# Prefetch of the first eight node tiles into the idle accumulator region for the first layer's row scaling, with the load and store schedule re-arranged around it

A Trainium2 kernel in raw Bass, reviewed for correctness before it was run.

## The reference

~~~python
import numpy as np
import jax
import jax.numpy as jnp
def _softmax(x, axis=-1):
    return jax.nn.softmax(x, axis=axis)
def _gelu(x):
    return jax.nn.gelu(x, approximate=True)
def _silu(x):
    return jax.nn.silu(x)
def _sigmoid(x):
    return jax.nn.sigmoid(x)
def _layernorm(x, axis=-1, eps=1e-05):
    m = jnp.mean(x, axis=axis, keepdims=True)
    v = jnp.var(x, axis=axis, keepdims=True)
    return (x - m) / jnp.sqrt(v + eps)
def _scatter_add(tgt, idx, src, axis=0):
    return tgt.at[idx].add(src)
def _segment_sum(src, seg, n):
    return jax.ops.segment_sum(src, seg, n)
kernel_name = 'mk_gnn_ffn_d1_gnn_r8_cf3b71'
def setup_inputs(seed: int=0):
    np.random.seed(seed)
    _w = jnp.asarray
    def _rec_inputs():
        import jax
        import jax.numpy as jnp
        _gk = jax.random.key(seed)
        x = -0.0002117 + 1 * jax.random.normal(jax.random.fold_in(_gk, 1), (12500, 256), jnp.float32)
        _s = jax.random.randint(jax.random.fold_in(_gk, 2), (100000,), 0, 12500, jnp.int32)
        _d = jax.random.randint(jax.random.fold_in(_gk, 3), (100000,), 0, 12500, jnp.int32)
        _loop = jnp.arange(12500, dtype=jnp.int32)
        src = jnp.concatenate([_s, _d, _loop])
        dst = jnp.concatenate([_d, _s, _loop])
        _o = jnp.argsort(dst, stable=True)
        src = src[_o]
        dst = dst[_o]
        return (x, src, dst)
    x, src, dst = _rec_inputs()
    def _L0_gnn_setup():
        import jax, jax.numpy as jnp
        import numpy as np
        N_NODES = 12500
        N_EDGES = 200000
        IN_CH = 256
        OUT_CH = 256
        BN_EPS = 1e-05
        def gcn_conv(x, W, b, src, dst, n_nodes):
            loop = jnp.arange(n_nodes)
            s = jnp.concatenate([src, loop])
            d = jnp.concatenate([dst, loop])
            ones = jnp.ones(s.shape[0], dtype=x.dtype)
            deg = jax.ops.segment_sum(ones, d, num_segments=n_nodes)
            dinv = jnp.where(deg > 0, jax.lax.rsqrt(deg), 0.0)
            norm = dinv[s] * dinv[d]
            xw = x @ W
            msg = xw[s] * norm[:, None]
            out = jax.ops.segment_sum(msg, d, num_segments=n_nodes)
            return out + b
        def batch_norm(x, gamma, beta):
            mean = jnp.mean(x, axis=0)
            var = jnp.mean(jnp.square(x - mean), axis=0)
            return (x - mean) * jax.lax.rsqrt(var + BN_EPS) * gamma + beta
        key = jax.random.key(seed)
        ks = jax.random.split(key, 8)
        x = jax.random.normal(ks[0], (N_NODES, IN_CH), dtype=jnp.float32)
        edge_index = jax.random.randint(ks[1], (2, N_EDGES), 0, N_NODES, dtype=jnp.int32)
        s1 = 1.0 / np.sqrt(IN_CH)
        s2 = 1.0 / np.sqrt(OUT_CH)
        W1 = jax.random.uniform(ks[2], (IN_CH, OUT_CH), jnp.float32, -s1, s1)
        b1 = jnp.zeros((OUT_CH,), jnp.float32)
        W2 = jax.random.uniform(ks[3], (OUT_CH, OUT_CH), jnp.float32, -s2, s2)
        b2 = jnp.zeros((OUT_CH,), jnp.float32)
        gamma1 = jnp.ones((OUT_CH,), jnp.float32)
        beta1 = jnp.zeros((OUT_CH,), jnp.float32)
        gamma2 = jnp.ones((OUT_CH,), jnp.float32)
        beta2 = jnp.zeros((OUT_CH,), jnp.float32)
        return {'x': x, 'edge_index': edge_index, 'W1': W1, 'b1': b1, 'W2': W2, 'b2': b2, 'gamma1': gamma1, 'beta1': beta1, 'gamma2': gamma2, 'beta2': beta2}
    _L0_gnn_all = _L0_gnn_setup()
    _L0_gnn_in = {k: v for k, v in _L0_gnn_all.items() if k in ('W1', 'b1', 'W2', 'b2', 'gamma1', 'beta1', 'gamma2', 'beta2')}
    del _L0_gnn_all
    def _L0_ffn_setup():
        import jax, jax.numpy as jnp
        import numpy as np
        E, D, H, TOP_K = (6, 256, 256, 2)
        ROUTER_H = D // 2
        key = jax.random.key(seed)
        ks = jax.random.split(key, 12)
        s = 1.0 / np.sqrt(D)
        sh = 1.0 / np.sqrt(H)
        sr = 1.0 / np.sqrt(ROUTER_H)
        return {'features': jax.random.normal(ks[0], (8, 512, D), dtype=jnp.float32), 'router_w1': jax.random.uniform(ks[1], (D, ROUTER_H), jnp.float32, -s, s), 'router_b1': jnp.zeros((ROUTER_H,), jnp.float32), 'router_w2': jax.random.uniform(ks[2], (ROUTER_H, E), jnp.float32, -sr, sr), 'router_b2': jnp.zeros((E,), jnp.float32), 'expert_w1': jax.random.uniform(ks[3], (E, D, H), jnp.float32, -s, s), 'expert_b1': jnp.zeros((E, H), jnp.float32), 'expert_w2': jax.random.uniform(ks[4], (E, H, H), jnp.float32, -sh, sh), 'expert_b2': jnp.zeros((E, H), jnp.float32), 'expert_w3': jax.random.uniform(ks[5], (E, H, D), jnp.float32, -sh, sh), 'expert_b3': jnp.zeros((E, D), jnp.float32)}
    _L0_ffn_all = _L0_ffn_setup()
    _L0_ffn_in = {k: v for k, v in _L0_ffn_all.items() if k in ('router_w1', 'router_b1', 'router_w2', 'router_b2', 'expert_w1', 'expert_b1', 'expert_w2', 'expert_b2', 'expert_w3', 'expert_b3')}
    del _L0_ffn_all
    return {'x': x, 'src': src, 'dst': dst, 'L0_gnn_W1': _L0_gnn_in['W1'], 'L0_gnn_b1': _L0_gnn_in['b1'], 'L0_gnn_W2': _L0_gnn_in['W2'], 'L0_gnn_b2': _L0_gnn_in['b2'], 'L0_gnn_gamma1': _L0_gnn_in['gamma1'], 'L0_gnn_beta1': _L0_gnn_in['beta1'], 'L0_gnn_gamma2': _L0_gnn_in['gamma2'], 'L0_gnn_beta2': _L0_gnn_in['beta2'], 'L0_ffn_router_w1': _L0_ffn_in['router_w1'], 'L0_ffn_router_b1': _L0_ffn_in['router_b1'], 'L0_ffn_router_w2': _L0_ffn_in['router_w2'], 'L0_ffn_router_b2': _L0_ffn_in['router_b2'], 'L0_ffn_expert_w1': _L0_ffn_in['expert_w1'], 'L0_ffn_expert_b1': _L0_ffn_in['expert_b1'], 'L0_ffn_expert_w2': _L0_ffn_in['expert_w2'], 'L0_ffn_expert_b2': _L0_ffn_in['expert_b2'], 'L0_ffn_expert_w3': _L0_ffn_in['expert_w3'], 'L0_ffn_expert_b3': _L0_ffn_in['expert_b3']}
def reference(x, src, dst, L0_gnn_W1, L0_gnn_b1, L0_gnn_W2, L0_gnn_b2, L0_gnn_gamma1, L0_gnn_beta1, L0_gnn_gamma2, L0_gnn_beta2, L0_ffn_router_w1, L0_ffn_router_b1, L0_ffn_router_w2, L0_ffn_router_b2, L0_ffn_expert_w1, L0_ffn_expert_b1, L0_ffn_expert_w2, L0_ffn_expert_b2, L0_ffn_expert_w3, L0_ffn_expert_b3):
    import jax
    import jax.numpy as jnp
    def _L0_gnn_ref(x, edge_index, W1, b1, W2, b2, gamma1, beta1, gamma2, beta2):
        import jax, jax.numpy as jnp
        import numpy as np
        N_NODES = 12500
        N_EDGES = 200000
        IN_CH = 256
        OUT_CH = 256
        BN_EPS = 1e-05
        def gcn_conv(x, W, b, src, dst, n_nodes):
            loop = jnp.arange(n_nodes)
            s = jnp.concatenate([src, loop])
            d = jnp.concatenate([dst, loop])
            ones = jnp.ones(s.shape[0], dtype=x.dtype)
            deg = jax.ops.segment_sum(ones, d, num_segments=n_nodes)
            dinv = jnp.where(deg > 0, jax.lax.rsqrt(deg), 0.0)
            norm = dinv[s] * dinv[d]
            xw = x @ W
            msg = xw[s] * norm[:, None]
            out = jax.ops.segment_sum(msg, d, num_segments=n_nodes)
            return out + b
        def batch_norm(x, gamma, beta):
            mean = jnp.mean(x, axis=0)
            var = jnp.mean(jnp.square(x - mean), axis=0)
            return (x - mean) * jax.lax.rsqrt(var + BN_EPS) * gamma + beta
        src, dst = (edge_index[0], edge_index[1])
        identity = x
        out = gcn_conv(x, W1, b1, src, dst, N_NODES)
        out = jax.nn.relu(batch_norm(out, gamma1, beta1))
        out = gcn_conv(out, W2, b2, src, dst, N_NODES)
        out = batch_norm(out, gamma2, beta2)
        out = jax.nn.relu(out + identity)
        return out
    def _L0_ffn_ref(features, router_w1, router_b1, router_w2, router_b2, expert_w1, expert_b1, expert_w2, expert_b2, expert_w3, expert_b3):
        import jax, jax.numpy as jnp
        import numpy as np
        E, D, H, TOP_K = (6, 256, 256, 2)
        ROUTER_H = D // 2
        rh = jax.nn.relu(features @ router_w1 + router_b1)
        expert_logits = jax.nn.softmax(rh @ router_w2 + router_b2, axis=-1)
        top_w, top_i = jax.lax.top_k(expert_logits, TOP_K)
        routing_weights = jax.nn.softmax(top_w, axis=-1)
        h1 = jax.nn.relu(jnp.einsum('bsd,edh->bseh', features, expert_w1) + expert_b1)
        h2 = jax.nn.relu(jnp.einsum('bseh,ehf->bsef', h1, expert_w2) + expert_b2)
        expert_out = jnp.einsum('bsef,efo->bseo', h2, expert_w3) + expert_b3
        sel = jnp.take_along_axis(expert_out, top_i[:, :, :, None], axis=2)
        combined = jnp.sum(sel * routing_weights[..., None], axis=2)
        return combined
    edge_index = jnp.stack([src, dst])
    x = x + _L0_gnn_ref(_layernorm(x, axis=-1), edge_index, L0_gnn_W1, L0_gnn_b1, L0_gnn_W2, L0_gnn_b2, L0_gnn_gamma1, L0_gnn_beta1, L0_gnn_gamma2, L0_gnn_beta2)
    x = x + _L0_ffn_ref(_layernorm(x, axis=-1)[None], L0_ffn_router_w1, L0_ffn_router_b1, L0_ffn_router_w2, L0_ffn_router_b2, L0_ffn_expert_w1, L0_ffn_expert_b1, L0_ffn_expert_w2, L0_ffn_expert_b2, L0_ffn_expert_w3, L0_ffn_expert_b3)[0]
    return x
_drawn_inputs = setup_inputs
def setup_inputs(seed=0):
    import zlib
    import numpy as np
    out = dict(_drawn_inputs(seed))
    spreads = {'L0_gnn_b1': (0.0, 0.8),
     'L0_gnn_b2': (0.0, 0.8),
     'L0_gnn_gamma1': (1.0, 0.2),
     'L0_gnn_beta1': (0.0, 0.1),
     'L0_gnn_gamma2': (1.0, 0.2),
     'L0_gnn_beta2': (0.0, 0.1),
     'L0_ffn_router_b1': (0.0, 0.363),
     'L0_ffn_router_b2': (0.0, 0.1),
     'L0_ffn_expert_b1': (0.0, 0.8),
     'L0_ffn_expert_b2': (0.0, 0.497),
     'L0_ffn_expert_b3': (0.0, 0.1)}
    factors = {}
    for name, (base, spread) in spreads.items():
        noise = np.random.default_rng([zlib.crc32(name.encode()), seed]).standard_normal(out[name].shape)
        drawn = base * np.exp(spread * noise) if base else spread * noise
        out[name] = jnp.asarray(drawn.astype(out[name].dtype))
    for name, factor in factors.items():
        out[name] = (out[name] * factor).astype(out[name].dtype)
    return out
~~~

## The kernel before

This version passed the check below.

Parts that the change does not touch are left out, as marked.

~~~python
from contextlib import ExitStack
import numpy as np
import concourse.bass as bass
from concourse import mybir
F32 = mybir.dt.float32
BF16 = mybir.dt.bfloat16
I32 = mybir.dt.int32
U32 = mybir.dt.uint32
ALU = mybir.AluOpType
ACT = mybir.ActivationFunctionType
AX = mybir.AxisListType
RMAX = bass.bass_isa.ReduceOp.max
RADD = bass.bass_isa.ReduceOp.add
P = 128
RB = 112
BPC = 4
CH = RB * BPC
EC = P
CPG = 8
GE = EC * CPG
WIN = 128
GWIN = 256
DCH = 16
TB = 2
TOK = P * TB
RING = 4
SLOTS = RING * CPG
STAGE = 16
QUAD = 4
STAGE_BUFS = 4
BIG = float(1 << 20)
EPS = 1e-5
def sizes(n_nodes, n_edges):
# ... lines 34 to 39 left out
    return n_chunks, n_groups, n_tables, stride
def wait(eng, sem, value):
    if not isinstance(value, int) or value > 0:
        eng.wait_ge(sem, value)
def hold(eng):
    eng.nop(nofuse=True)
class Chain:
    def __init__(self, eng, sem):
        self.eng, self.sem, self.base, self.n = eng, sem, 0, 0
    def begin(self, base):
        self.base, self.n = base, 0
    def step(self, instruction):
        self.n += 1
        instruction.then_inc(self.sem, 1)
        self.eng.wait_ge(self.sem, self.base + self.n)
def gnn_moe(nc, N, E, x, src, dst, W1, b1, W2, b2, gamma1, beta1, gamma2, beta2,
            rw1, rb1, rw2, rb2, ew1, eb1, ew2, eb2, ew3, eb3, out):
    D = x.shape[1]
    KH = D // P
    NX = ew1.shape[0]
    NCH, NG, NT, STRIDE = sizes(N, E)
    STRIDES = NG // STRIDE
    NPAD = NCH * CH
    NBLK = NCH * BPC
    NW = -(-NPAD // GWIN)
    WIDTH = max(NPAD, NW * GWIN)
    WMAX = NPAD - WIN
    TG = min(NT * P, NG + 16)
    TAIL = N - (NCH - 1) * CH
    PAIRS = NCH // 2
    LOW = P // 4
    NHI = NPAD // LOW
    HALF = NHI // 2
    DSTEPS = NG * CPG // DCH
    DBUF, DBASE = 4, 2
    HWIN = 12
    NBASE = DSTEPS // DBASE
    LEAD = 2
    TABLE_BANKS = NT * GE // 512
    BASE_GROUPS = NG // NBASE
    LATE = 4 * min(2, NCH // 12, WIDTH // (4 * BPC * (D + 9)))
    EARLY = NCH - LATE
    ROW = D + 4 + NX + 1
    ROW += ROW % 2
    XR = NPAD + TOK
    SLOPE, MARGIN = 0.98 * N * GE / E, CH // 8
    def line(n):
        return min(float(WMAX), SLOPE * n - MARGIN)
    CATCH = min(g for g in range(STRIDES) if line(g * STRIDE + LEAD) >= (g + 1) * CH)
    NEAR_END = min(n for n in range(NG + 1) if n == NG or line(n) >= (STRIDES + 1) * CH)
    DUOS = [(a, b) for a in range(NX) for b in range(a + 1, NX)]
    NDUO = len(DUOS)
    ON_ACT = (NDUO + 1) // 2
    TILES = (NPAD + NDUO * (TOK - 1)) // TOK
    assert 3 < CATCH < STRIDES - 1 and NCH == STRIDES + 2 and NEAR_END <= NG - LEAD
    assert all(line(g * STRIDE + LEAD) >= (g + (g >= CATCH)) * CH for g in range(STRIDES))
    assert D == 256 and 3 <= STRIDES <= NCH + 1 and PAIRS >= 4 and NPAD % P == 0 and NHI % 4 == 0 and HALF <= GWIN and DSTEPS % DBUF == 0 and 0 < LATE and NCH % 4 == 0 and WIDTH >= LATE * BPC * (D + 9) + 3 * BPC * D and LATE < EARLY // 2 and HALF >= 2 * HWIN and NHI // 4 <= P and NHI + HWIN <= 512 and DSTEPS >= 4 and NBLK <= P and 2 * TABLE_BANKS <= 8 and NG % RING == 0 and (NG * CPG) % (STAGE * STAGE_BUFS) == 0 and 0 < TAIL <= CH and rw1.shape[1] == P and TILES <= P and NX <= 8 and KH * TOK <= 512 and TB * D <= 512
    t_dram = [nc.dram_tensor(f"messages_{n}", (NPAD, D), F32, kind="Internal").ap() for n in (1, 2)]
    routed = nc.dram_tensor("routed_rows", (NDUO * XR + TOK, ROW), F32, kind="Internal").ap()
    w_dram = nc.dram_tensor("window_starts", (NT * P,), I32, kind="Internal").ap()
    dinv_dram = nc.dram_tensor("dinv_row", (NPAD,), F32, kind="Internal").ap()
    with ExitStack() as ctx:
        def sb(name, shape, dt=F32):
            return ctx.enter_context(nc.sbuf_tensor(name, shape, dt))
        def sem(name):
            return ctx.enter_context(nc.semaphore(name))
        def sems(name, n):
            return [sem(f"{name}{i}") for i in range(n)]
        acc = sb("acc", [P, KH, WIDTH])
        spare = sb("spare", [P, WIDTH])
        tables = sb("tables", [P, 2 * max(TG * CPG, KH * 2 * CH)])
        relT = tables[:, 0:TG * CPG]
        srcT = tables[:, TG * CPG:2 * TG * CPG]
        ring = sb("ring", [P, 2 * BPC * ROW + KH * CH])
        z_mem = sb("z_mem", [P, KH * CH])
        rows_mem = sb("rows_mem", [P, 4 * BPC * D])
# ... lines 116 to 122 left out
        relk = sb("relk", [P, CPG])
        wrow = sb("wrow", [1, NT * P], I32)
        bnst = sb("bnst", [P, KH, NCH, 6])
        ln_part = sb("ln_part", [RB, 3, BPC])
# ... lines 127 to 130 left out
        dn = sb("dn", [NBLK, RB])
        wlo = sb("wlo", [P, NT])
        whi = sb("whi", [P, NT])
        w_int = sb("w_int", [P, NT], I32)
        flags = sb("flags", [P, 4])
        bad_int = sb("bad_int", [P, 1], I32)
# ... lines 137 to 140 left out
        ps = ctx.enter_context(nc.psum_tensor("ps", [P, 8, 512], F32))
        accflat = acc[:, :, :].rearrange("p k n -> p (k n)")
        TE = NT * GE
        dst_i = accflat[:, 0:TE].bitcast(I32).rearrange("p (t e) -> p t e", t=NT)
        src_i = accflat[:, TE:2 * TE].bitcast(I32).rearrange("p (t e) -> p t e", t=NT)
        dst_f = accflat[:, 2 * TE:3 * TE].rearrange("p (t e) -> p t e", t=NT)
        src_f = accflat[:, 3 * TE:4 * TE].rearrange("p (t e) -> p t e", t=NT)
        tmp_f = accflat[:, 4 * TE:5 * TE].rearrange("p (t e) -> p t e", t=NT)
        iota_i = accflat[:, 5 * TE:5 * TE + GWIN].bitcast(I32)
        lent = [5 * TE + GWIN]
        def lend(n_bytes):
            a = accflat[:, lent[0]:lent[0] + n_bytes // 4]
            lent[0] += n_bytes // 4
            assert lent[0] <= KH * WIDTH
            return a
        group_i, group_f, group_lo = lend(4 * NT).bitcast(I32), lend(4 * NT), lend(4 * NT)
        dstT_i, digit_i = lend(4 * TG * CPG).bitcast(I32), lend(4 * TG * CPG).bitcast(I32)
        loT, hiT = lend(2 * TG * CPG).bitcast(BF16), lend(2 * TG * CPG).bitcast(BF16)
        hrT, hfT = lend(2 * TG * CPG).bitcast(BF16), lend(4 * TG * CPG)
        highT = [hiT, hrT]
        w_all, base_i, base_f = lend(4 * NT * P).bitcast(I32), lend(4 * NBASE).bitcast(I32), lend(4 * NBASE)
        zeros_bf = lend(2 * P).bitcast(BF16)
        deg_check, deg_bad = lend(16), lend(4).bitcast(I32)
# ... lines 164 to 168 left out
        src3 = srcT.bitcast(I32).rearrange("p (g j) -> p g j", j=CPG)
        srcidx = srcT.bitcast(I32)
        dg = ring[0:NHI // 4, 0:P]
        counted_in = ring[0:LOW, P:P + NHI]
        slots = spare[:, 0:SLOTS * D].rearrange("p (s f) -> p s f", s=SLOTS)
        onehot_mem = spare[:, SLOTS * D:SLOTS * D + CPG * GWIN]
        onehot = onehot_mem.rearrange("p (u j w) -> p u j w", u=2, j=CPG)
        onehot_gen = onehot_mem.rearrange("p (j w) -> p j w", j=CPG)
        dinv_all = spare[:, 0:NPAD]
        dinv_at = SLOTS * D + CPG * GWIN
        dinv_now, dinv_last = spare[:, dinv_at:dinv_at + CH], [spare[:, dinv_at + n * CH:dinv_at + (n + 1) * CH] for n in (1, 2)]
        lin_tmps = [rbuf[:, u, :, :].rearrange("p b f -> p (b f)")[:, 0:KH * CH].rearrange("p (k n) -> p k n", k=KH) for u in range(2)]
        y_row = [mem[0:RB, n * BPC * D:(n + 1) * BPC * D].rearrange("p (b f) -> p b f", b=BPC)
                 for mem in (ring, rows_mem) for n in range(2)]
        v_row = [buf[0:RB, u, :, :] for buf in (xbuf, rbuf) for u in range(2)]
        LATE_BLOCKS = LATE * BPC
        x_late = spare[0:RB, 0:LATE_BLOCKS * D].rearrange("p (b f) -> p b f", f=D)
        st_late = spare[0:RB, LATE_BLOCKS * D:LATE_BLOCKS * (D + 6)].rearrange("p (b s) -> p b s", s=6)
        sum_late, dif_late, m2_late = [spare[0:RB, LATE_BLOCKS * (D + n):LATE_BLOCKS * (D + n + 1)] for n in (6, 7, 8)]
        v_early = [mem[0:RB, at:at + BPC * D].rearrange("p (b f) -> p b f", b=BPC)
                   for mem, at in [(spare, LATE_BLOCKS * (D + 9) + n * BPC * D) for n in range(3)] + [(ring, 0)]]
        def v_rows_of(t, q):
            return v_early[q] if not isinstance(t, int) or t < EARLY else x_late[:, (t - EARLY) * BPC:(t - EARLY + 1) * BPC, :]
        def in_rows(eng, body):
            for t in range(4):
                body(t, t)
            with eng.Fori(1, EARLY // 4) as i:
                for q in range(4):
                    body(i * 4 + q, q)
            for t in range(EARLY, NCH):
                body(t, t % 4)
        class Region:
            def __init__(self, mem, start=0):
                self.mem, self.at = mem, start
            def take(self, parts, *shape):
                n = int(np.prod(shape))
                a = self.mem[0:parts, self.at:self.at + n]
                self.at += n
                assert self.at <= self.mem.shape[1]
                if len(shape) == 1:
                    return a
                names = "abcd"[:len(shape)]
                return a.rearrange(f"p ({' '.join(names)}) -> p {' '.join(names)}", **dict(zip(names, shape)))
        ln_bias = ln_tmp[:, 1, :]
        B2 = 2 * BPC
        EA, EB = 2 * KH * D + 2 * KH + 1, KH * D + D
        old_dinv = Region(spare)
        x_in = [[xbuf[0:RB, 0, :, :], xbuf[0:RB, 1, :, :]], [old_dinv.take(RB, BPC, D) for _ in range(2)]]
# ... lines 217 to 237 left out
        XBUFS = len(xrow)
        X_ID, X_BEST, X_SHIFT, X_RSTD = [slice(D + n, D + n + 1) for n in range(4)]
        X_LOGITS, X_NEXT, X_EXPS = slice(D + 4, D + 4 + NX), slice(D + 4 + NX, D + 5 + NX), slice(D + 4, D + 5 + NX)
# ... lines 241 to 247 left out
        WX_CHUNKS = min(NCH, -(-NX * (EA + EB) // CH))
# ... lines 249 to 265 left out
        RANKS = 128
# ... lines 267 to 316 left out
        NCONST = 2 + 6
        NROUTER, NEXPERT = 4, 4 * NX + 2 * KH
        GATHERS = NG * CPG
        DINV_FREE = dinv_at // CH
        DINV_PARTS = [(0, 4), (4, DINV_FREE), (DINV_FREE, NCH)]
        DINV_WAITS = [0, 4, 4]
        PER_ROUND = RING * CPG // STAGE
        STAGES = PER_ROUND * (NG // RING) + 3
        L1, L2 = 0, 1
        def nodes(ap, t):
            return ap[bass.ds(t * CH, CH), :].rearrange("(b p) f -> p b f", p=RB)
        def in_pairs(eng, body, last=PAIRS):
            for u in range(2):
                body(u, u)
# ... lines 331 to 334 left out
        def turned_rows(q):
            return ps[0:RB, 2 * q:2 * q + 2, :].rearrange("p a (b f) -> p (a b) f", b=2)
        def in_fours(eng, body, first=0, last=NCH):
            for t in range(first, 4):
                body(t, t % 4)
# ... lines 340 to 343 left out
            for t in range(max(NCH - 4, 4), last):
                body(t, t % 4)
        def strides(eng, fours, finish, begin=None):
            per = STRIDE // RING
            assert per == 2
# ... lines 349 to 387 left out
        fill_flat = fill.rearrange("p b f -> p (b f)")
        def fill_region(eng, e):
            tail = eng.value_load(tail_int[0:1, e:e + 1], min_val=e * XR, max_val=e * XR + NPAD)
            eng.dma_start(routed[bass.ds(tail, TOK), :].rearrange(whole, b=TB), fill_flat).then_inc(filled, 16)
        def routing(eng, body):
            for i in range(-1, PAIRS):
                body(i, i % XBUFS, i + 1 < PAIRS, i + 2 < PAIRS)
        def tiles(eng, body):
            for u in range(2):
                body(u, u, TILES > u + 1, TILES > u + 2)
            last = (TILES - 2) // 2
            if last > 1:
                with eng.Fori(1, last) as i:
                    for u in range(2):
                        body(i * 2 + u, u, True, True)
            for s in range(2 * last, TILES):
                body(s, s % 2, TILES > s + 1, TILES > s + 2)
        def each_tile(eng, body):
            in_pairs(eng, body, TILES // 2)
            if TILES % 2:
                body(TILES - 1, 0)
        block = ctx.enter_context(nc.Block())
        @block.sync
        def _(sp):
            sp.dma_start(dst_i, dst.rearrange("(t q e) -> q t e", q=P, e=GE)).then_inc(edges_in, 16)
            sp.dma_start(src_i, src.rearrange("(t q e) -> q t e", q=P, e=GE)).then_inc(edges_in, 16)
            for n, w in enumerate((W1, W2)):
                sp.dma_start(wconv[:, n, :, :], w.rearrange("(k p) n -> p k n", p=P)).then_inc(consts_in, 16)
            with nc.allow_non_contiguous_dma(reason="small vectors, one feature a partition"):
                for n, v in enumerate((b1, gamma1, beta1, b2, gamma2, beta2)):
                    sp.dma_start(vec[:, n, :], v.rearrange("(k p) -> p k", p=P)).then_inc(consts_in, 16)
            sp.wait_ge(w_ready, 1)
            with nc.allow_non_contiguous_dma(reason="one window start a partition"):
                sp.dma_start(w_dram.rearrange("(t q) -> q t", q=P), w_int[:, :]).then_inc(w_row, 16)
            sp.wait_ge(w_row, 16)
            sp.dma_start(wrow[:, :], w_dram.rearrange("(o n) -> o n", o=1)).then_inc(w_row, 16)
            sp.dma_start(w_all, w_dram.rearrange("(o n) -> o n", o=1).to_broadcast([P, NT * P])).then_inc(w_row, 16)
            def stat_load(t, u):
                wait(sp, stats_done, t - 1)
                sp.dma_start(xbuf[0:RB, u, :, :], nodes(x, t)).then_inc(stat_x_in[u], 16)
            def late_load(n):
                sp.dma_start(x_late[:, bass.ds(n * BPC, BPC), :], nodes(x, EARLY + n)).then_inc(late_in, 16)
            for u in range(2):
                stat_load(u, u)
            with sp.Fori(1, LATE + 1) as i:
                for u in range(2):
                    stat_load(i * 2 + u, u)
                late_load(i - 1)
            if LATE + 1 < EARLY // 2:
                with sp.Fori(LATE + 1, EARLY // 2) as i:
                    for u in range(2):
                        stat_load(i * 2 + u, u)
            sp.wait_ge(dinv_ready, 1)
            sp.dma_start(dinv_dram.rearrange("(h l) -> h l", l=P), dg[:, :]).then_inc(dn_in, 16)
            sp.wait_ge(dn_in, 16)
            sp.dma_start(dn[:, :], dinv_dram.rearrange("(n p) -> n p", p=RB)).then_inc(dn_in, 16)
            sp.wait_ge(stats_done, EARLY)
            def v_load(t, q):
                wait(sp, v_ready, t - 3)
                sp.dma_start(v_row[q], nodes(x, t)).then_inc(x_in_sem[q], 16)
            def v_store(t, q):
                sp.wait_ge(v_ready, t + 1)
                sp.dma_start(nodes(t_dram[0], t), v_rows_of(t, q)).then_inc(stored[q], 16)
            for q in range(4):
                v_load(q, q)
            with sp.Fori(1, EARLY // 4) as i:
                for q in range(4):
                    v_store(i * 4 + q - 4, q)
                    v_load(i * 4 + q, q)
            for t in range(EARLY - 4, NCH):
                v_store(t, t % 4)
            for q in range(4):
                sp.wait_ge(stored[q], 16 * (NCH // 4))
            dinv_row = dinv_dram.rearrange("(o n) -> o n", o=1)
            def dinv_load(run):
                def load(out, t, done):
                    sp.dma_start(out, dinv_row[:, bass.ds(t * CH, CH)].to_broadcast([P, CH])).then_inc(done, 16)
                for n in range(2):
                    load(dinv_last[n], STRIDES + n, dinv_last_in)
                load(dinv_now, 0, dinv_in)
                with sp.Fori(1, STRIDES) as t:
                    sp.wait_ge(lin_scaled[run], t)
                    load(dinv_now, t, dinv_in)
            sp.wait_ge(v_turned, NCH)
            dinv_load(L1)
            sp.wait_ge(agg_done, 1)
            for n, (t0, t1) in enumerate(DINV_PARTS):
                if t1 == NCH:
                    sp.wait_ge(lin_scaled[L1], NCH)
                sp.dma_start(dinv_all[:, t0 * CH:t1 * CH], dinv_row[:, t0 * CH:t1 * CH].to_broadcast([P, (t1 - t0) * CH])).then_inc(dinv_part[n], 16)
            def y_store(t, q):
                sp.wait_ge(y_copied[q % 2], half(t, q % 2) + 1)
                sp.dma_start(nodes(t_dram[1], t), y_row[q]).then_inc(stored[q], 16)
            in_fours(sp, y_store)
            dinv_load(L2)
            sp.wait_ge(lin_scaled[1], NCH)
            with nc.allow_non_contiguous_dma(reason="small vectors, one feature a partition"):
                sp.dma_start(rw1_sb, rw1.rearrange("(k p) n -> p k n", p=P)).then_inc(router_in, 16)
# ... lines 486 to 488 left out
            def x_load(t, q):
                wait(sp, x1_done, t - 3)
                sp.dma_start(x_in[q // 2][q % 2], nodes(x, t)).then_inc(x_in_sem[q], 16)
            for q in range(4):
                x_load(q, q)
            with sp.Fori(1, NCH // 4) as i:
                for q in range(4):
                    x_load(i * 4 + q, q)
# ... lines 497 to 514 left out
            def tile_load(s, u):
                wait(sp, y_biased, 3 * s - 5 if not isinstance(s, int) or s >= 2 else 0)
                hold(sp)
                at = sp.value_load(tile_int[0:1, 2, bass.ds(s, 1)], min_val=0, max_val=NDUO * XR)
# ... lines 519 to 525 left out
        def _(pool):
            pool.memset(ident[:, :], 0.0).then_inc(ident_ready, 1)
            pool.iota(iota_i, pattern=[[1, GWIN]], base=0, channel_multiplier=0).then_inc(iota_ready, 1)
            pool.iota(group_i, pattern=[[P, NT]], base=0, channel_multiplier=1).then_inc(group_ready, 1)
            pool.wait_ge(ident_ready, 1)
            pool.affine_select(out=ident[:, :], in_=ident[:, :], compare_op=ALU.not_equal, fill=1.0, base=0,
# ... lines 532 to 537 left out
            def gathers(layer):
                pool.wait_ge(v_turned, NCH)
                for q in range(4):
                    pool.wait_ge(stored[q], 16 * (NCH // 4) * (layer + 1))
                def gather(i, n):
                    block = i * STAGE_BUFS + n
                    pool.wait_ge(stage_ready, block + 1 + layer * STAGES)
                    for s in range(STAGE):
                        c = n * STAGE + s
                        if c % CPG == 0:
                            g = i * (STAGE_BUFS * STAGE // CPG) + c // CPG
                            wait(pool, groups_used, g - RING + 1 + layer * NG)
                            hold(pool)
                        pool.indirect_dma_start(
                            out=slots[:, c % SLOTS, :], out_offset=None, in_=t_dram[layer],
                            in_offset=bass.IndirectOffsetOnAxis(ap=idx_stage[:, n, s:s + 1], axis=0),
                        ).then_inc(got[c % SLOTS // QUAD], 16)
                for n in range(STAGE_BUFS):
                    gather(0, n)
                with pool.Fori(1, GATHERS // (STAGE_BUFS * STAGE)) as i:
                    for n in range(STAGE_BUFS):
                        gather(i, n)
            gathers(L1)
            gathers(L2)
            pool.wait_ge(agg_done, 2)
            pool.iota(iota_pb, pattern=[[RB, B2]], base=0, channel_multiplier=1).then_inc(masks_made, 1)
            pool.memset(tri_f, 1.0).then_inc(masks_made, 1)
            pool.memset(up_to, 1.0).then_inc(masks_made, 1)
            pool.wait_ge(masks_made, 3)
            pool.affine_select(out=tri_f, in_=tri_f, compare_op=ALU.is_gt, fill=0.0, base=0, pattern=[[1, RB]],
                               channel_multiplier=-1).then_inc(masks_made, 1)
            pool.affine_select(out=up_to, in_=up_to, compare_op=ALU.is_ge, fill=0.0, base=0, pattern=[[1, NDUO], [-1, NDUO]],
                               channel_multiplier=0).then_inc(masks_made, 1)
            for e in range(NX):
                pool.memset(mark[:, e:e + 1], -float(1 << (NX - 1 - e)))
            for n, (a, b) in enumerate(DUOS):
                pool.memset(duo_mark[:, n:n + 1], -float((1 << (NX - 1 - a)) + (1 << (NX - 1 - b))))
            for n, duo_next in enumerate(DUOS[1:] + DUOS[-1:]):
                pool.memset(steps_of[:, 0, n:n + 1], float(duo_next[0] - DUOS[n][0]))
                pool.memset(steps_of[:, 1, n:n + 1], float(duo_next[1] - DUOS[n][1]))
            for n, (base, limit) in enumerate(((0.0, BIG), (1.0, BIG), (0.0, float(NDUO * XR)))):
                pool.memset(tile_base[:, n:n + 1], base)
                last = pool.memset(tile_limit[:, n:n + 1], limit)
            last.then_inc(masks_made, 1)
            def route(i, q):
                pool.wait_ge(rows_ready, i + 1)
                hold(pool)
                for b in range(B2):
                    pool.indirect_dma_start(
                        out=routed, out_offset=bass.IndirectOffsetOnAxis(ap=addr_int[:, q, b:b + 1], axis=0),
                        in_=xrow[q][:, b, :], in_offset=None).then_inc(routed_out[q], 16)
            with pool.Fori(0, PAIRS // XBUFS) as j:
                for q in range(XBUFS):
                    route(j * XBUFS + q, q)
            for i in range(PAIRS - PAIRS % XBUFS, PAIRS):
                route(i, i % XBUFS)
            def put_rows(s, u):
                pool.wait_ge(y_weighted, s + 1)
                wait(pool, added[1 - u], 16 * TB * (half(s - 1, 1 - u) + 1) if not isinstance(s, int) or s > 0 else 0)
                hold(pool)
                for b in range(TB):
# ... lines 599 to 605 left out
        def _(act):
            act.wait_ge(dst_turned, 1)
            for n in range(NT):
                ng = min(P, TG - n * P)
                turned = turned_table(NT + n)
                last = act.activation(src3[:, n * P:n * P + ng, :], turned[:, 0:ng, :], ACT.Copy)
            last.then_inc(src_kept, 1)
            unused = rbuf[0:RB, 0, :, :]
            row_steps = Chain(act, row_chain)
# ... lines 615 to 637 left out
            def v_keep(t, q):
                act.wait_ge(v_turned, t + 1)
                hold(act)
                act.activation(acc[:, :, bass.ds(t * CH, CH)], ps[:, 2 * q:2 * q + KH, 0:CH], ACT.Copy).then_inc(v_kept, 1)
            in_fours(act, v_keep)
            def aggregate(layer):
# ... lines 644 to 652 left out
                def keep_window(g, u):
                    act.wait_ge(groups_used, g + 1 + layer * NG)
                    wait(act, win_turned, g - 1 + layer * NG if not isinstance(g, int) or g > 1 else 0)
                    hold(act)
                    act.activation(win_rows[:, u, :], ps[0:WIN, u, 0:D], ACT.Copy).then_inc(win_kept, 1)
# ... lines 658 to 662 left out
                def add_bias(t):
                    act.wait_ge(lin_scaled[layer], t + 1)
                    hold(act)
                    for k in range(KH):
# ... lines 667 to 686 left out
                act.activation(bn_sc[:, 0, :], bn_sc[:, 1, :], ACT.Sqrt).then_inc(bn_sd, 1)
            act.wait_ge(src_kept, 1)
            act.wait_ge(consts_in, 16 * NCONST)
            act.wait_ge(flag_ready, 1)
# ... lines 691 to 698 left out
            def copy_y(t, q):
                act.wait_ge(y_turned, t + 1)
                act.wait_ge(stored[q], 16 * (NCH // 4 + t // 4))
                hold(act)
                act.activation(y_row[q], turned_rows(q), ACT.Copy).then_inc(y_copied[1], 1)
# ... lines 704 to 715 left out
            def norm_x(t, u, par):
                act.wait_ge(x_in_sem[par * 2 + u], 16 * (EARLY // 4 + t // 4 + 1))
                wait(act, x1_done, t - 1)
                hold(act)
# ... lines 720 to 851 left out
        def _(dve):
# ... lines 853 to 899 left out
            dve.wait_ge(tables_turned, 1)
            keep_table(rel3).then_inc(tables_ready, 1)
            dve.wait_ge(w_row, 48)
            first_w = w_all[:, 0:NG].rearrange("p (b g) -> p b g", g=BASE_GROUPS)[:, :, 0]
# ... lines 904 to 948 left out
            dve.tensor_copy(counted_in, deg_sums[:, 0:NHI]).then_inc(deg_kept, 1)
            dve.wait_ge(late_in, 16 * LATE)
            for b in range(LATE_BLOCKS // 2):
                dve.bn_stats(st_late[:, b, :], x_late[:, b, :])
# ... lines 953 to 960 left out
            dve.reciprocal(dg, dg).then_inc(dinv_ready, 1)
            dve.wait_ge(stats_done, EARLY)
            early = ln_tmp[:, 0, 0:NBLK - LATE_BLOCKS]
            dve.tensor_scalar(early, early, EPS, None, ALU.add).then_inc(root_wanted, 1)
# ... lines 965 to 969 left out
            def aggregate(run):
# ... lines 971 to 979 left out
                def fast(g, u):
# ... lines 981 to 984 left out
                    dve.wait_ge(win_turned, g + 1 + run * NG)
                    wait(dve, ev_fast, g + run * NG if not isinstance(g, int) or g > 0 else 0)
                    dve.tensor_tensor(sums(w, WIN), sums(w, WIN), ps[:, 2 + u, 0:KH * WIN].rearrange("p (k w) -> p k w", k=KH),
                                      ALU.add).then_inc(ev_fast, 1)
# ... lines 989 to 1008 left out
                def scale(t, bank=4, freed=None):
# ... lines 1010 to 1018 left out
                    hold(dve)
                    dve.tensor_tensor(tmp_of(t), ps[:, bank:bank + KH, 0:CH], part, ALU.mult).then_inc(lin_scaled[run], 1)
                def stats(t, width=CH):
                    dve.wait_ge(lin_biased[run], t + 1)
# ... lines 1023 to 1030 left out
                def stride_end(t):
                    scale(t)
                    if not isinstance(t, int) or t > 0:
                        stats(t - 1)
                with dve.If(bad == 0):
# ... lines 1036 to 1038 left out
                    dve.wait_ge(ev_fast, NG * (run + 1))
                    dve.memset(marker[:, run, 3:4], 0.0).then_inc(agg_done, 1)
                    for t in range(STRIDES, NCH):
                        scale(t, last_banks(t), t - 1)
                        stats(t - 1)
                with dve.Else():
                    dve.memset(marker[:, run, 0:1], 0.0).then_inc(mm_gen[run], 1)
                    dve.memset(marker[:, run, 1:2], 0.0).then_inc(ev_gen[run], 1)
                    dve.memset(marker[:, run, 4:5], 0.0).then_inc(rk_gen[run], 1)
                    with dve.Fori(0, NG) as g:
                        general(g)
                    dve.wait_ge(ev_gen[run], NG * NW + 1)
                    dve.memset(marker[:, run, 3:4], 0.0).then_inc(agg_done, 1)
                    scale(0)
                    with dve.Fori(1, STRIDES) as t:
                        stats(t - 1)
                        scale(t)
                    for t in range(STRIDES, NCH):
                        stats(t - 1)
                        scale(t)
                step(stats(NCH - 1, TAIL))
                for k in range(KH):
                    last = dve.bn_aggr(bn_mv[:, k, :], bnst[:, k, :, :].rearrange("p t s -> p (t s)"))
                step(last)
                dve.tensor_scalar(bn_sc[:, 1, :], bn_mv[:, :, 1], EPS, None, ALU.add).then_inc(bn_var, 1)
                dve.wait_ge(bn_sd, run + 1)
                step(dve.reciprocal(bn_sc[:, 1, :], bn_sc[:, 0, :]))
                step(dve.tensor_tensor(bn_sc[:, 2, :], vec[:, 3 * run + 1, :], bn_sc[:, 1, :], ALU.mult))
                step(dve.tensor_tensor(bn_sc[:, 3, :], bn_mv[:, :, 0], bn_sc[:, 2, :], ALU.mult))
                dve.tensor_tensor(bn_sc[:, 3, :], vec[:, 3 * run + 2, :], bn_sc[:, 3, :], ALU.subtract).then_inc(bn_ready, 1)
            dve.wait_ge(dn_turned, 1)
            step(dve.tensor_copy(dcol[:, :], ps[0:RB, 7, 0:NBLK]))
            step(dve.tensor_tensor(dcol[:, :], dcol[:, :], ln_rstd[:, :], ALU.mult))
            def v_rows(t, q):
                rows = v_rows_of(t, q)
                if not isinstance(t, int) or t < EARLY:
                    dve.wait_ge(x_in_sem[q], 16 * (t // 4 + 1))
                    wait(dve, stored[q], 16 * (t // 4))
                    wait(dve, v_turned, t - 3)
                    hold(dve)
                    x_rows = v_row[q]
                else:
                    x_rows = rows
                for b in range(BPC):
                    at = t * BPC + b
                    last = dve.tensor_scalar(rows[:, b, :], x_rows[:, b, :], ln_mean[:, bass.ds(at, 1)],
                                             dcol[:, bass.ds(at, 1)], ALU.subtract, ALU.mult)
                last.then_inc(v_ready, 1)
            in_rows(dve, v_rows)
            dve.wait_ge(consts_in, 16 * NCONST)
            dve.wait_ge(v_kept, NCH)
            for q in range(4):
                dve.wait_ge(stored[q], 16 * (NCH // 4))
            aggregate(L1)
            def scale_y(t):
                dve.wait_ge(relu_done, t + 1)
                hold(dve)
# ... lines 1096 to 1098 left out
            def scale_and_copy(t, q):
                for n in (1, 2):
                    if isinstance(t, int) and t + 1 == DINV_WAITS[n]:
                        dve.wait_ge(dinv_part[n], 16)
                if not isinstance(t, int) or t + 1 < NCH:
                    scale_y(t + 1)
                if q % 2 == 0:
                    dve.wait_ge(y_turned, t + 1)
                    dve.wait_ge(stored[q], 16 * (NCH // 4 + t // 4))
                    hold(dve)
                    dve.tensor_copy(y_row[q], turned_rows(q)).then_inc(y_copied[0], 1)
# ... lines 1110 to 1114 left out
            dve.wait_ge(y_turned, NCH)
            aggregate(L2)
            step(dve.memset(run_bf, 0.0))
            dve.memset(ones_bf, 1.0).then_inc(ones_made, 1)
# ... lines 1119 to 1127 left out
            VAR_STEPS, ROUTE_STEPS, PLACE_STEPS = 4, 13, 2
# ... lines 1129 to 1290 left out
            TILE_STEPS = 4
# ... lines 1292 to 1362 left out
        def _(pe):
# ... lines 1364 to 1373 left out
            turn_table(dst_f, 0)
            turn_table(src_f, NT).then_inc(dst_turned, 1)
            pe.wait_ge(rel_ready, 1)
            pe.wait_ge(dst_kept, 1)
            turn_table(dst_f, 0).then_inc(tables_turned, 1)
            pe.wait_ge(src_kept, 1)
            pe.wait_ge(ident_ready, 3)
            pe.wait_ge(base_ready, 1)
# ... lines 1382 to 1421 left out
            pe.wait_ge(flag_ready, 1)
            pe.wait_ge(tables_ready, 1)
            bad = pe.value_load(bad_int[0:1, 0:1], min_val=0, max_val=1)
            def aggregate(run):
# ... lines 1426 to 1433 left out
                def turn_window(g, u):
                    pe.wait_ge(win_kept, g + 1 + run * NG)
                    wait(pe, ev_fast, g - 1 + run * NG if not isinstance(g, int) or g > 1 else 0)
                    hold(pe)
                    for k in range(KH):
# ... lines 1439 to 1467 left out
                def lin_begin(t):
                    wait(pe, lin_scaled[run], t)
                    for m in range(KH - 1):
                        lin_part(t, m)
# ... lines 1472 to 1482 left out
                with pe.If(bad == 0):
# ... lines 1484 to 1487 left out
                    lin_part(STRIDES, 1, last_banks(STRIDES)).then_inc(lin_done[run], 1)
                    pe.wait_ge(lin_scaled[run], STRIDES)
                    pe.wait_ge(ev_fast, NG * (run + 1))
                    lin_part(STRIDES + 1, 0, last_banks(STRIDES + 1))
                    lin_part(STRIDES + 1, 1, last_banks(STRIDES + 1)).then_inc(lin_done[run], 1)
                with pe.Else():
                    with pe.Fori(0, NG // RING) as i:
                        for q in range(RING):
                            general(i, q)
                    pe.wait_ge(agg_done, run + 1)
                    lin(0)
                    with pe.Fori(1, NCH) as t:
# ... lines 1500 to 1502 left out
            def v_turn(t, q):
                pe.wait_ge(v_ready, t + 1)
                wait(pe, v_kept, t - 3)
                for b in range(BPC):
                    for k in range(KH):
                        last = turn(ps[:, 2 * q + k, b * RB:(b + 1) * RB], v_rows_of(t, q)[:, b, k * P:(k + 1) * P])
                last.then_inc(v_turned, 1)
            in_rows(pe, v_turn)
            pe.wait_ge(consts_in, 16 * NCONST)
# ... lines 1512 to 1607 left out
            def hidden(layer, s, u, x):
                if layer == 0:
                    pe.wait_ge(xT_done, s + 1)
                    pe.wait_ge(expert_a, 2 * s + x + 1)
                    for f in (h2_act, h2_dve):
                        wait(pe, f, 2 * s + x - 1 if not isinstance(s, int) or s > 0 else 0)
                    rhs, done = xT, l1_done
                else:
# ... lines 1616 to 1649 left out
_INS = ["x", "src", "dst", "L0_gnn_W1", "L0_gnn_b1", "L0_gnn_W2", "L0_gnn_b2", "L0_gnn_gamma1", "L0_gnn_beta1",
        "L0_gnn_gamma2", "L0_gnn_beta2", "L0_ffn_router_w1", "L0_ffn_router_b1", "L0_ffn_router_w2", "L0_ffn_router_b2",
        "L0_ffn_expert_w1", "L0_ffn_expert_b1", "L0_ffn_expert_w2", "L0_ffn_expert_b2", "L0_ffn_expert_w3", "L0_ffn_expert_b3"]
def kernel(**inputs):
# ... lines 1654 to 1662 left out
    for name in _INS:
# ... lines 1664 to 1670 left out
        args.append(nc.dram_tensor(f"in_{name}_dram", a.shape, _mybir.dt.from_np(a.dtype), kind="ExternalInput").ap())
    shape = (n_chunks * CH + P, inputs["x"].shape[1])
    args.append(nc.dram_tensor("out_0_dram", shape, _mybir.dt.float32, kind="ExternalOutput").ap())
# ... lines 1674 to 1677 left out
~~~

## The change

The row-scaling pass at the start of layer 1 used to wait for its first loads of `x` until the layer-norm statistics were done. The change loads the first `HELD` = `LATE` tiles early into `x_held`, a view of `acc` whose edge tables are dead once `tables_ready` and `src_kept` have fired, so DVE can scale them without waiting for fresh loads. The ordinary `v_row` loads then start at tile `HELD`, and the unrolled prologue of `in_rows` grows to match. The Pool engine's mask building is also moved behind the last linear scaling of layer 2.

~~~diff
--- before.py
+++ after.py
@@ -78,8 +78,9 @@
     TABLE_BANKS = NT * GE // 512
     BASE_GROUPS = NG // NBASE
     LATE = 4 * min(2, NCH // 12, WIDTH // (4 * BPC * (D + 9)))
     EARLY = NCH - LATE
+    HELD = LATE
     ROW = D + 4 + NX + 1
     ROW += ROW % 2
     XR = NPAD + TOK
     SLOPE, MARGIN = 0.98 * N * GE / E, CH // 8
@@ -90,8 +91,9 @@
     DUOS = [(a, b) for a in range(NX) for b in range(a + 1, NX)]
     NDUO = len(DUOS)
     ON_ACT = (NDUO + 1) // 2
     TILES = (NPAD + NDUO * (TOK - 1)) // TOK
+    assert HELD % 4 == 0 and 4 <= HELD <= EARLY - 8 and HELD * BPC * D <= 5 * NT * GE and BPC * D >= CH
     assert 3 < CATCH < STRIDES - 1 and NCH == STRIDES + 2 and NEAR_END <= NG - LEAD
     assert all(line(g * STRIDE + LEAD) >= (g + (g >= CATCH)) * CH for g in range(STRIDES))
     assert D == 256 and 3 <= STRIDES <= NCH + 1 and PAIRS >= 4 and NPAD % P == 0 and NHI % 4 == 0 and HALF <= GWIN and DSTEPS % DBUF == 0 and 0 < LATE and NCH % 4 == 0 and WIDTH >= LATE * BPC * (D + 9) + 3 * BPC * D and LATE < EARLY // 2 and HALF >= 2 * HWIN and NHI // 4 <= P and NHI + HWIN <= 512 and DSTEPS >= 4 and NBLK <= P and 2 * TABLE_BANKS <= 8 and NG % RING == 0 and (NG * CPG) % (STAGE * STAGE_BUFS) == 0 and 0 < TAIL <= CH and rw1.shape[1] == P and TILES <= P and NX <= 8 and KH * TOK <= 512 and TB * D <= 512
     t_dram = [nc.dram_tensor(f"messages_{n}", (NPAD, D), F32, kind="Internal").ap() for n in (1, 2)]
@@ -186,14 +188,15 @@
         st_late = spare[0:RB, LATE_BLOCKS * D:LATE_BLOCKS * (D + 6)].rearrange("p (b s) -> p b s", s=6)
         sum_late, dif_late, m2_late = [spare[0:RB, LATE_BLOCKS * (D + n):LATE_BLOCKS * (D + n + 1)] for n in (6, 7, 8)]
         v_early = [mem[0:RB, at:at + BPC * D].rearrange("p (b f) -> p b f", b=BPC)
                    for mem, at in [(spare, LATE_BLOCKS * (D + 9) + n * BPC * D) for n in range(3)] + [(ring, 0)]]
+        x_held = accflat[0:RB, 0:HELD * BPC * D].rearrange("p (t f) -> p t f", t=HELD)
         def v_rows_of(t, q):
             return v_early[q] if not isinstance(t, int) or t < EARLY else x_late[:, (t - EARLY) * BPC:(t - EARLY + 1) * BPC, :]
         def in_rows(eng, body):
-            for t in range(4):
-                body(t, t)
-            with eng.Fori(1, EARLY // 4) as i:
+            for t in range(HELD):
+                body(t, t % 4)
+            with eng.Fori(HELD // 4, EARLY // 4) as i:
                 for q in range(4):
                     body(i * 4 + q, q)
             for t in range(EARLY, NCH):
                 body(t, t % 4)
@@ -426,14 +429,20 @@
                 wait(sp, stats_done, t - 1)
                 sp.dma_start(xbuf[0:RB, u, :, :], nodes(x, t)).then_inc(stat_x_in[u], 16)
             def late_load(n):
                 sp.dma_start(x_late[:, bass.ds(n * BPC, BPC), :], nodes(x, EARLY + n)).then_inc(late_in, 16)
+            def held_load(t, q):
+                sp.dma_start(x_held[:, t, :].rearrange("p (b f) -> p b f", b=BPC), nodes(x, t)).then_inc(x_in_sem[q], 16)
             for u in range(2):
                 stat_load(u, u)
             with sp.Fori(1, LATE + 1) as i:
                 for u in range(2):
                     stat_load(i * 2 + u, u)
                 late_load(i - 1)
+            sp.wait_ge(tables_ready, 1)
+            sp.wait_ge(src_kept, 1)
+            for t in range(HELD):
+                held_load(t, t % 4)
             if LATE + 1 < EARLY // 2:
                 with sp.Fori(LATE + 1, EARLY // 2) as i:
                     for u in range(2):
                         stat_load(i * 2 + u, u)
@@ -448,10 +457,13 @@
             def v_store(t, q):
                 sp.wait_ge(v_ready, t + 1)
                 sp.dma_start(nodes(t_dram[0], t), v_rows_of(t, q)).then_inc(stored[q], 16)
             for q in range(4):
-                v_load(q, q)
-            with sp.Fori(1, EARLY // 4) as i:
+                sp.wait_ge(x_in_sem[q], 16 * HELD // 4)
+                v_load(HELD + q, q)
+            for t in range(HELD):
+                v_store(t, t % 4)
+            with sp.Fori(HELD // 4 + 1, EARLY // 4) as i:
                 for q in range(4):
                     v_store(i * 4 + q - 4, q)
                     v_load(i * 4 + q, q)
             for t in range(EARLY - 4, NCH):
@@ -558,9 +570,9 @@
                     for n in range(STAGE_BUFS):
                         gather(i, n)
             gathers(L1)
             gathers(L2)
-            pool.wait_ge(agg_done, 2)
+            pool.wait_ge(lin_scaled[L2], NCH)
             pool.iota(iota_pb, pattern=[[RB, B2]], base=0, channel_multiplier=1).then_inc(masks_made, 1)
             pool.memset(tri_f, 1.0).then_inc(masks_made, 1)
             pool.memset(up_to, 1.0).then_inc(masks_made, 1)
             pool.wait_ge(masks_made, 3)
@@ -1070,9 +1082,15 @@
             step(dve.tensor_copy(dcol[:, :], ps[0:RB, 7, 0:NBLK]))
             step(dve.tensor_tensor(dcol[:, :], dcol[:, :], ln_rstd[:, :], ALU.mult))
             def v_rows(t, q):
                 rows = v_rows_of(t, q)
-                if not isinstance(t, int) or t < EARLY:
+                if isinstance(t, int) and t < HELD:
+                    dve.wait_ge(x_in_sem[q], 16 * HELD // 4)
+                    wait(dve, stored[q], 16 * (t // 4))
+                    wait(dve, v_turned, t - 3)
+                    hold(dve)
+                    x_rows = x_held[:, t, :].rearrange("p (b f) -> p b f", b=BPC)
+                elif not isinstance(t, int) or t < EARLY:
                     dve.wait_ge(x_in_sem[q], 16 * (t // 4 + 1))
                     wait(dve, stored[q], 16 * (t // 4))
                     wait(dve, v_turned, t - 3)
                     hold(dve)
~~~

## The check

The check is the build for the chip, then a run in the instruction-level simulator with its race detector on. The run must end, and the outputs must be finite and agree with the reference within bounds. The ways it can end:

A. it passes
B. a data race: two accesses to the same memory (SBUF, PSUM or DRAM) that nothing orders, a PSUM bank conflict among them
C. a semaphore race: a wait that different increments can meet, or an increment or clear that is not ordered with a wait and can change what the wait sees
D. deadlock or hang: instructions wait on each other for ever, whether the build finds the cycle, the simulator stops, or the run times out
E. NaN or inf turns up in an output or on the way
F. wrong values: finite, but they differ from the reference by more than the check allows
G. a read of memory that was never written or still holds another tile's data, or an access out of bounds
H. the build refuses the kernel: no space, an operand or instruction that the hardware rules do not allow, or a check of the builder such as low-precision accumulation
I. the chip stops the program with an error

## The review, before the run

Sizes: the asserts fix NCH = 28 and STRIDES = 26. So NG = 208, NT = 2, NPAD = WIDTH = 12544, LATE = 8, EARLY = 20 and HELD = 8. The new assert holds: 8 <= 12, 8192 <= 10240 and 1024 >= 448.

**`x_held` against the edge tables.** It covers `accflat` columns 0 to 8191, which are `dst_i`, `src_i`, `dst_f` and `src_f`. PE's last turn of `dst_f` raises `tables_turned`. DVE then raises `tables_ready`, and ACT raises `src_kept` after the turned `src_f`. SP waits for both before `held_load`. This looks safe, unless left-out DVE code reads `dst_f` after `tables_ready`.

**`x_held` against `v_keep`.** ACT writes columns 448t to 448t+447 after `v_turned` >= t+1, so DVE has already read held tiles 0 to t. Those columns lie in held tiles numbered at most t. The second feature half starts at column 12544, outside the view. Safe.

**`x_in_sem[q]`.** There are two held loads, one prologue load and two loop loads, so 5 × 16. This matches `EARLY // 4` in `norm_x`. DVE waits for 32, which needs both held loads complete. SP also waits for 32 before it puts another load on that semaphore. Safe.

**`stored[q]`.** Stores cover tiles 0–7, then 8–15 in `Fori(3, 5)`, then 16–27. That is seven per semaphore, as later waits expect.

**Pool.** `lin_scaled[L2]` reaches NCH in either branch, so the later wait can be met.

**Order of SP's waits against DVE's, the least trusted place.** The prologue is now:

`sp.wait_ge(x_in_sem[q], 16 * HELD // 4)`
`v_load(HELD + q, q)`

for q = 0 to 3, and only afterwards `for t in range(HELD): v_store(t, t % 4)`.

`v_load` is unchanged and begins with `wait(sp, v_ready, t - 3)`. Formerly its prologue had t = 0 to 3, so every value was zero or less and `wait` emitted nothing. With t = 8 to 11 the values are 5, 6, 7 and 8. SP must therefore see `v_ready` >= 5 before it issues any store.

On DVE, `v_rows` increments `v_ready` once per tile. Tiles 0 to 3 wait for `stored[q]` >= 0, which is no wait, and for `v_turned` of at most 0. They run and bring `v_ready` to 4. Tile 4 executes `wait(dve, stored[q], 16 * (t // 4))`, that is `stored[0]` >= 16, because it rewrites `v_early[0]`.

The only store that can raise `stored[0]` at this stage is `v_store(0, 0)` on SP. The `y_store` increments come a phase later in the same SP stream. SP has not reached `v_store(0, 0)`, because it sits in `v_load(8, 0)` waiting for `v_ready` >= 5.

The cycle is closed: SP waits for DVE's fifth tile, DVE's fifth tile waits for SP's first store, and that store stands behind SP's wait. PE stops after turning tile 3, and ACT stops in `v_keep(4, 0)`. No other path raises either semaphore, and no data or timing can break the cycle.

SP's wait has no purpose for these four loads. It protects `v_row[q]` from being overwritten while tile t−4 is read, but tiles 4 to 7 now come from `x_held`. With HELD = 4 the waits would be 1 to 4, and DVE reaches those without any store. At HELD = 8 the prologue runs past the four `v_early` buffers that stores must free.

**Could something fail earlier?** Operand shapes are ordinary views. The held loads sit after the 18 statistics loads and wait only for table work that does not depend on later SP work. No new numerics or unwritten reads appear before the stall.

The Trainium skill's "Debugging Trainium Hangs" page lists an unsatisfiable set of semaphore waits as a usual cause of a kernel-level hang, and this is one.

Chances: A 2%, B 3%, C 1%, D 91%, E 0.5%, F 1%, G 0.5%, H 1%, I 0%.

Forecast: D.

## The result

The version deadlocked.

~~~text
DeadlockException: Deadlock detected!
simulate(): machine quiescent with 5 timeline(s) still parked — deadlock:
  core 0 I-11701: parked on SemWait { wait: SyncWait { sync_type: semaphore, id: 172, ant_name: Some("v_ready"), wait_mode: sem_ge_imm, wait_value: Some(5), wait_reg: None }, receive_overhead_ns: 12 }
  core 0 I-145: parked on SemWait { wait: SyncWait { sync_type: semaphore, id: 172, ant_name: Some("v_ready"), wait_mode: sem_ge_imm, wait_value: Some(5), wait_reg: None }, receive_overhead_ns: 0 }
  core 0 I-2155: parked on SemWait { wait: SyncWait { sync_type: semaphore, id: 173, ant_name: Some("v_turned"), wait_mode: sem_ge_reg, wait_value: None, wait_reg: Some("Activation_tmp_2152") }, receive_overhead_ns: 4 }
  core 0 I-5639: parked on SemWait { wait: SyncWait { sync_type: semaphore, id: 177, ant_name: Some("stored0"), wait_mode: sem_ge_imm, wait_value: Some(16), wait_reg: None }, receive_overhead_ns: 11 }
  core 0 I-730: parked on SemWait { wait: SyncWait { sync_type: semaphore, id: 173, ant_name: Some("v_turned"), wait_mode: sem_ge_imm, wait_value: Some(28), wait_reg: None }, receive_overhead_ns: 8 }
  Core 0: DVE waits for SP, SP waits for DVE.
  The program has branches, so an instruction said to be still to come may never run.
  Core 0: DVE is stuck at I-5639 (EventSemaphore, just before kernel.py:1102): stored0 (Sem177) is 0 and must be >= 16. SP I-156 (DMACopy, kernel.py:459) would add 16, but comes 7 instructions after I-145, where SP is stuck; 8 more instructions would add to it.
  Core 0: SP is stuck at I-145 (DMACopy, kernel.py:456): v_ready (Sem172) is 4 and must be >= 5. DVE I-5643 (TensorScalarPtr, kernel.py:1102) would add 1, but comes 4 instructions after I-5639, where DVE is stuck; 15 more instructions would add to it.
  Core 0: PL is stuck at I-730 (EventSemaphore, just after kernel.py:549): v_turned (Sem173) is 4 and must be >= 28. PE I-11709 (Matmult, kernel.py:1384) would add 1, but comes 8 instructions after I-11701, where PE is stuck; 15 more instructions would add to it.
  Core 0: PE is stuck at I-11701 (EventSemaphore, just before kernel.py:1384): v_ready (Sem172) is 4 and must be >= 5. DVE I-5643 (TensorScalarPtr, kernel.py:1102) would add 1, but comes 4 instructions after I-5639, where DVE is stuck; 15 more instructions would add to it.
  Core 0: ACT is stuck at I-2155 (EventSemaphore, just before kernel.py:653): v_turned (Sem173) is 4 and must be >= 5. PE I-11709 (Matmult, kernel.py:1384) would add 1, but comes 8 instructions after I-11701, where PE is stuck; 15 more instructions would add to it.
~~~

## The repair

A later version passed the same check. Against the failing version:

~~~diff
--- before.py
+++ after.py
@@ -446,19 +446,19 @@
                 with sp.Fori(LATE + 1, EARLY // 2) as i:
                     for u in range(2):
                         stat_load(i * 2 + u, u)
             sp.wait_ge(dinv_ready, 1)
             sp.dma_start(dinv_dram.rearrange("(h l) -> h l", l=P), dg[:, :]).then_inc(dn_in, 16)
             sp.wait_ge(dn_in, 16)
             sp.dma_start(dn[:, :], dinv_dram.rearrange("(n p) -> n p", p=RB)).then_inc(dn_in, 16)
             sp.wait_ge(stats_done, EARLY)
             def v_load(t, q):
-                wait(sp, v_ready, t - 3)
+                wait(sp, v_ready, t - 3 if not isinstance(t, int) else 0)
                 sp.dma_start(v_row[q], nodes(x, t)).then_inc(x_in_sem[q], 16)
             def v_store(t, q):
                 sp.wait_ge(v_ready, t + 1)
                 sp.dma_start(nodes(t_dram[0], t), v_rows_of(t, q)).then_inc(stored[q], 16)
             for q in range(4):
                 sp.wait_ge(x_in_sem[q], 16 * HELD // 4)
                 v_load(HELD + q, q)
             for t in range(HELD):
                 v_store(t, t % 4)
~~~

## Why

The fault lies in an old wait that the new prologue calls with larger tile numbers. `v_load` begins with `wait(sp, v_ready, t - 3)`, and `wait` emits nothing for an integer of zero or less. Before the change the prologue ran `v_load(q, q)` for tiles 0 to 3, so the values were -3 to 0 and no wait existed.

The change calls `v_load(HELD + q, q)` with `HELD` = 8. The tiles are 8 to 11 and the values 5 to 8. These calls stand ahead of `for t in range(HELD):` with `v_store(t, t % 4)`.

In code order on SP, the wait in `v_load(8, 0)` for `v_ready` >= 5 comes first and `v_store(0, 0)` comes later. In code order on DVE, tile 4's `wait(dve, stored[q], 16 * (t // 4))` comes first, and the instruction that raises `v_ready` to 5 comes later.

DVE's tiles 0 to 3 need no store, because 16 * 0 emits no wait, and their waits on `v_turned` are zero or less. They bring `v_ready` to 4. Tile 4 rewrites `v_early[0]`, so it needs `stored[0]` >= 16. SP waits for DVE's fifth increment while DVE waits for a store that stands behind SP's wait.

The message agrees:

- SP is stuck at `kernel.py:456`, the DMA line of `v_load`, with `v_ready` at 4 and 5 wanted.
- DVE is stuck with `stored0` at 0 and 16 wanted. The instruction named as the source is SP's DMA at `kernel.py:459`, the DMA line of `v_store`, 7 instructions further on. That distance fits three remaining pairs of an `x_in_sem` wait and a load, then the first store.
- After the fifth increment, "15 more instructions would add to it". That fits held tiles 5 to 7, four in the loop body and eight late tiles.

The other three engines are held up by this pair. PE wants `v_ready` >= 5 for tile 4. ACT wants a fifth `v_turned`. Pool stands at `pool.wait_ge(v_turned, NCH)`, which is 28.

The repair changes one line to `wait(sp, v_ready, t - 3 if not isinstance(t, int) else 0)`. Only the four prologue calls pass an integer, so they lose the wait. The loop calls pass a register value and keep it.

That is a cure and not a way round the check. The wait keeps a load from overwriting `v_row[q]` while tile t-4 is read from it. For tiles 8 to 11 the tile four earlier is 4 to 7, and DVE reads those from `x_held`. `v_row` is made of `xbuf` and `rbuf`, and `sp.wait_ge(stats_done, EARLY)` stands before the prologue. In the loop, `v_load(12 + q, q)` still waits for `v_ready` >= 9 + q, which says that tile 8 + q has been read. The later version passed with the race detector on.

The other lines of the change needed no repair. The new assert, `x_held`, `held_load`, the waits on `tables_ready`, `src_kept` and `x_in_sem[q]`, and Pool's `pool.wait_ge(lin_scaled[L2], NCH)` all stand in the version that passed. Pool never reached its new wait in the failing run.

Issuing the stores of tiles 0 to 3 ahead of the four loads should also break the cycle (not run), since each of those stores needs only `v_ready` of 1 to 4. With `HELD` = 4 the old wait should be met (not run). The evidence does not show which order of loads and stores is faster.

## On a chip

A chip would hang too, since the cycle is made of semaphore waits in the fixed instruction order of SP and DVE, and no timing can break it. This rests on the code and on the Trainium skill's page "Debugging Trainium Hangs", which names an unsatisfiable set of semaphore waits as a cause of kernel hangs.

## The review in hindsight

The review named the fault and chose the right letter. The step that decided it was to put the new arguments into the unchanged helper: "With t = 8 to 11 the values are 5, 6, 7 and 8." It then asked how far DVE could get without a store, found four tiles, and placed `v_store(0, 0)` behind SP's wait.

Its predicted values match the message: `v_ready` at 4 with 5 wanted, and `stored0` at 0 with 16 wanted. It also foresaw that PE stops after tile 3 and ACT in `v_keep` for tile 4, and it said that the wait has no purpose for these four loads, which is what the repair acts on.

It did not list Pool among the parked engines. That is an omission of a consequence and leaves the cause untouched.

## What to carry to other kernels

When a prologue starts at a later trip, put the new trip numbers into every unchanged helper it calls: a wait such as t - 3 that used to vanish at zero or below may now be real. Then count how many trips the other engine can finish before it needs something from this engine, and see whether that something stands behind the new wait. Here four output buffers allowed four tiles, and the first wait asked for five. Before dropping such a wait, name the buffer it guards and check that nothing still reads or writes it in those trips. The repair drops the wait for its four integer calls and keeps it in the loop.
